# A change to a kernel

A Trainium2 kernel in raw Bass. Each change is traced through the code before it is run; then its result is given, and at the end why.

## The kernel

This version passes the check below. Parts that the changes do not touch are left out, as marked.

~~~python
from contextlib import ExitStack
import concourse.bass as bass
from concourse import mybir
F32 = mybir.dt.float32
U32 = mybir.dt.uint32
ALU = mybir.AluOpType
ACT = mybir.ActivationFunctionType
AX = mybir.AxisListType
P = 128
class Signal:
    def __init__(self, sem, per_batch):
        self.sem, self.per = sem, per_batch
    def at(self, b, k):
        return self.sem, b * self.per + k
    def all(self, b):
        return self.sem, (b + 1) * self.per
# ... lines 17 to 19 left out
    def sem(self, use):
        return self.sems[use % len(self.sems)]
    def all(self, use):
        return self.sem(use), (use // len(self.sems) + 1) * self.per
# ... lines 24 to 37 left out
def adaln_kernel(nc, ins, out, counts):
    pe, act, dve, pool, sp = nc.tensor, nc.scalar, nc.vector, nc.gpsimd, nc.sync
    B, S, D = ins["L0_attn_x"].shape
    TT, KD = S // P, D // P
# ... lines 42 to 44 left out
    E, _, HR = ins["L0_ffn_ew1"].shape
    KR = HR // P
    INTER = ins["L1_attn_W_in"].shape[1] // 2
    KI = INTER // P
    NST = ins["L1_attn_A_log"].shape[1]
    DTR = ins["L1_attn_W_dt"].shape[0]
    KC = ins["L1_attn_conv_w"].shape[1]
    PAD = KC - 1
    DH = ins["w1_T"].shape[1]
# ... lines 54 to 60 stand in the diff
    SA, CA, GA, SB_, CB, GB = range(NMOD)
    def scratch(name, shape):
# ... lines 63 to 68 stand in the diff
        return weights.rearrange("(k p) n -> p k n", p=P)
    def over_partitions(vector):
        return vector.partition_broadcast(P)
    x_in_v, x_mid_v, out_v = map(token_tiles, (ins["L0_attn_x"], x_mid, out))
    with ExitStack() as top:
        def signal(name, per_batch=1):
            return Signal(top.enter_context(nc.semaphore(name)), per_batch)
        def buffer_signal(name, buffers, per_use=16):
            return BufferSignal([top.enter_context(nc.semaphore(f"{name}{i}")) for i in range(buffers)], per_use)
        def sb_in(stack):
            return lambda name, shape, dt=F32: stack.enter_context(nc.sbuf_tensor(name, shape, dt))
        keep = sb_in(top)
        banks = [top.enter_context(nc.psum_tensor(f"bank{i}", [P, 512], F32)) for i in range(8)]
        ident = keep("ident", [P, P])
        minus_half = keep("minus_half", [P, TT])
        mod_T = keep("mod_T", [P, 2, B, NMOD * KD])
        w_in = keep("w_in", [P, KD, 2 * INTER])
        w_x = keep("w_x", [P, KI, NBC])
        w_dt = keep("w_dt", [DTR, INTER])
        w_out = keep("w_out", [P, KI, D])
        conv_w = keep("conv_w", [P, KC, KI])
        conv_b = keep("conv_b", [P, KI])
# ... lines 91 to 97 stand in the diff
            def __init__(self, name, sb):
                self.stat6 = sb(f"{name}_stat6", [P, TT, 6])
# ... lines 100 to 130 stand in the diff
            return i
        def products(out_, lhs, rhs, nk):
            for k in range(nk):
                i = pe.matmul(out_, lhs(k), rhs(k), start=(k == 0), stop=(k == nk - 1))
            return i
        def token_products(bank, n, lhs, rhs, nk):
            for j in range(2):
                t = 2 * n + j
                i = products(bank[:, j * D:(j + 1) * D], lambda k: lhs(k)[:, t * P:(t + 1) * P], rhs, nk)
            return i
        def pair_of(tile, n):
            return tile[:, 2 * n:2 * n + 2, :]
        def bank_pair(bank):
            return bank[:, :].rearrange("p (t d) -> p t d", t=2)
        def mod_col(layer, b, which, k):
            j = which * KD + k
            return mod_T[:, layer, b, j:j + 1]
        consts_made = signal("consts_made")
# ... lines 149 to 152 left out
        mod_stored = signal("mod_stored", 32)
        qk_weights_in, hid_weights_in = signal("qk_weights_in"), signal("hid_weights_in")
# ... lines 155 to 161 stand in the diff
            w_qk = sb("w_qk", [P, KD, HID])
            w_hid = sb("w_hid", [P, KD, 2 * HID])
# ... lines 164 to 167 left out
            w_up = sb("w_up", [P, E, KD, HR])
# ... lines 169 to 176 left out
            iota_e = sb("iota_e", [P, E])
            xA = [sb(f"xA{i}", [P, TT, D]) for i in range(3)]
            rowsA = [sb(f"rowsA{i}", [P, 4, D]) for i in range(3)]
            norm1, norm2, norm3 = Norm("norm1", sb), Norm("norm2", sb), Norm("norm3", sb)
# ... lines 181 to 250 left out
            def att_emptied(b, n):
                before, m = att_order[att_place[b, n] - 4]
                return ATT[m][0].at(before, ATT[m][1])
            def ffn_emptied(b, n):
                before, m = ffn_order[ffn_place[b, n] - 4]
# ... lines 256 to 259 left out
            def setup_sync():
# ... lines 261 to 286 left out
                sp.dma_start(a_neg[:, :, :], ins["L1_attn_A_log"].rearrange("(k p) n -> p k n", p=P)).then_inc(a_log_in.sem, 16)
                sp.dma_start(w_in[:, :, :], k_tiles(ins["L1_attn_W_in"])).then_inc(ssm_weights_in.sem, 16)
                sp.dma_start(w_x[:, :, :], k_tiles(ins["L1_attn_W_x"])).then_inc(ssm_weights_in.sem, 16)
                sp.dma_start(w_dt[:, :], ins["L1_attn_W_dt"]).then_inc(ssm_weights_in.sem, 16)
                sp.dma_start(w_out[:, :, :], k_tiles(ins["L1_attn_W_out"])).then_inc(ssm_weights_in.sem, 16)
                sp.dma_start(conv_w[:, :, :], ins["L1_attn_conv_w"]).then_inc(ssm_weights_in.sem, 16)
                sp.dma_start(conv_b[:, :], ins["L1_attn_conv_b"]).then_inc(ssm_weights_in.sem, 16)
                sp.dma_start(b_dt[:, :], ins["L1_attn_b_dt"]).then_inc(ssm_weights_in.sem, 16)
                sp.dma_start(d_skip[:, :], ins["L1_attn_D"]).then_inc(ssm_weights_in.sem, 16)
                for j, name in enumerate(("w1_s", "w2_s", "h1_s", "h2_s")):
                    sp.dma_start(sc_in[:, j, :], ins[f"L1_ffn_{name}"]).then_inc(mlp_scales_in.sem, 16)
# ... lines 298 to 313 stand in the diff
            def setup_tensor():
                pe.wait_ge(consts_made.sem, 2)
                pe.wait_ge(*c_act_made.all(0))
                for l in range(2):
                    for k in range(KD):
                        o = (l * KD + k) * B
                        i = pe.transpose(banks[0][:, o:o + B], c_act[:, l, k * P:(k + 1) * P], ident[0:B, 0:B])
                i.then_inc(cT_turned.sem, 1)
                pe.wait_ge(*cT_made.all(0))
                for l in range(2):
                    pe.wait_ge(*wmod_in[l].all(0))
                    for c in range(3):
                        bank = banks[1 + 3 * l + c]
# ... lines 327 to 329 left out
                for l in range(2):
                    bank = banks[6 + l]
# ... lines 332 to 334 left out
            def setup_vector():
# ... lines 336 to 348 left out
                for which in (GA, GB):
# ... lines 350 to 359 left out
                    dve.tensor_tensor(r, sgn[:, :, :], mag[:, :, :], ALU.mult).then_inc(mod_step.sem, 1)
                    done += 6
                for l in range(2):
                    dve.wait_ge(modT_turned.sem, l + 1)
                    dve.tensor_copy(mod_T[:, l, :, :].rearrange("p b j -> p j b"),
                                    banks[6 + l][:, 0:NMOD * KD * B].rearrange("p (j b) -> p j b", b=B)).then_inc(modT_made.sem, 1)
            def decay_rates_scalar():
                act.wait_ge(a_log_in.sem, 16)
                act.activation(a_neg[:, :, :], a_neg[:, :, :], ACT.Exp).then_inc(a_exped.sem, 1)
# ... lines 369 to 374 stand in the diff
                yield x1_at(b) - 60
                if b >= 3:
# ... lines 377 to 381 left out
                sp.dma_start(rowsA[b % 3][:, 0:3, :], mod_rows[0, b, 0:3].partition_broadcast(P)).then_inc(rowsA_in.sem(b), 16)
                sp.dma_start(rowsA[b % 3][:, 3:4, :], mod_rows[0, b, GB:GB + 1].partition_broadcast(P)).then_inc(rowsA_in.sem(b), 16)
            def att_vector(b):
# ... lines 385 to 387 left out
                norm_stats(norm1, b, x)
                yield x1 - 20
                if b:
# ... lines 391 to 397 stand in the diff
                dve.tensor_tensor(h_tok[:, :, :], xhatA[:, :, :], row_of(b, CA).broadcast_to([P, TT, D]), ALU.mult
                                  ).then_inc(h_step.sem, 1)
                yield x1 - 16
                dve.wait_ge(*h_step.at(b, 1))
                dve.tensor_tensor(h_tok[:, :, :], h_tok[:, :, :], row_of(b, SA).broadcast_to([P, TT, D]), ALU.add
# ... lines 403 to 422 left out
                for d in range(KH):
                    bank = att_bank(b, 14 + d)
# ... lines 425 to 439 left out
                for n in range(2):
                    bank = att_bank(b, 18 + n)
                    hp, xp = pair_of(h_tok, n), pair_of(x, n)
# ... lines 443 to 445 left out
                    dve.tensor_tensor(hp, hp, bank_pair(bank), ALU.add).then_inc(wo_added.sem, 1)
                    dve.wait_ge(*wo_added.at(b, n + 1))
                    dve.tensor_tensor(hp, hp, row_of(b, GA).broadcast_to([P, 2, D]), ALU.mult).then_inc(wo_gated.sem, 1)
                    dve.wait_ge(*wo_gated.at(b, n + 1))
                    dve.tensor_tensor(xp, xp, hp, ALU.add).then_inc(x1_made.sem, 1)
            def att_pool(b):
                x1 = x1_at(b)
                yield x1 - 23
                norm_rstd(norm1, b)
# ... lines 455 to 461 stand in the diff
                                   ).then_inc(hb_made.sem, 1)
                for t in range(TT):
# ... lines 464 to 467 left out
                    pool.tensor_tensor(k_tok[:, t, :], k_tok[:, t, :], os_rows[:, 1, 0, :], ALU.mult).then_inc(k_scaled.sem, 1)
# ... lines 469 to 472 left out
            def att_scalar(b):
                x1 = x1_at(b)
                for k in range(KD):
                    bank = att_bank(b, k)
# ... lines 477 to 486 left out
                for j in range(2 * KH):
                    d, half = divmod(j, 2)
                    bank = att_bank(b, 6 + j)
# ... lines 490 to 497 left out
                for d in range(KH):
                    bank = att_bank(b, 14 + d)
                    yield x1 + 16.5 + 1.8 * d
                    act.wait_ge(*sim_neg.at(b, d + 1))
                    act.activation(bank[:, :], bank[:, :], ACT.Exp, bias=smax[:, d:d + 1], scale=1.0 / S,
                                   accum_out=esum[:, d:d + 1]).then_inc(sim_exp.sem, 1)
            def att_tensor(b):
                x1 = x1_at(b)
                def tile(n):
                    if att_place[b, n] >= 4:
# ... lines 508 to 514 stand in the diff
                pe.wait_ge(*nT_made.all(b))
                if b == 0:
                    pe.wait_ge(qk_weights_in.sem, 6 * 16)
                for t in range(TT):
                    yield x1 + 2 + t
                    products(tile(2 + t)[:, :], lambda k: nT[:, k, t * P:(t + 1) * P], lambda k: w_qk[:, k, :], KD
# ... lines 521 to 523 left out
                for j in range(2 * KH):
                    d, half = divmod(j, 2)
# ... lines 526 to 550 left out
            def ffn_vector(b):
# ... lines 552 to 604 left out
                for m in range(KS):
                    bank = ffn_bank(b, 4 + 2 * m)
# ... lines 607 to 612 left out
                for e in range(E):
                    for n in range(2):
                        bank = ffn_bank(b, down_tile[e] + n)
# ... lines 616 to 632 left out
            def ffn_scalar(b):
                x1 = x1_at(b)
                for k in range(KD):
                    bank = ffn_bank(b, k)
# ... lines 637 to 640 left out
                    act.activation(fT[b % 2][:, k, :], bank[:, :], ACT.Identity, bias=mod_col(0, b, SB_, k),
                                   scale=mod_col(0, b, CB, k)).then_inc(fT_made.sem, 1)
                bank = ffn_bank(b, 2)
# ... lines 644 to 647 left out
                for m in range(KS):
                    bank = ffn_bank(b, 3 + 2 * m)
# ... lines 650 to 656 left out
                for n in range(2):
                    bank = ffn_bank(b, 11 + n)
# ... lines 659 to 663 left out
                for e in range(E):
                    for m in range(KR):
                        bank = ffn_bank(b, up_tile[e] + m)
# ... lines 667 to 672 left out
                        act.activation(e_act[:, e % 2, m, :], bank[:, :], ACT.Gelu).then_inc(up_act.sem, 1)
            def ffn_tensor(b):
                x1 = x1_at(b)
                f = fT[b % 2]
                def tile(n):
                    if ffn_place[b, n] >= 4:
                        pe.wait_ge(*ffn_emptied(b, n))
                    return ffn_bank(b, n)
# ... lines 681 to 687 stand in the diff
                pe.wait_ge(*fT_made.all(b))
                if b == 0:
                    pe.wait_ge(shared_weights_in.sem, 5 * 16)
                bank = tile(2)
                for t in range(TT):
                    i = products(bank[:, t * E:(t + 1) * E], lambda k: f[:, k, t * P:(t + 1) * P], lambda k: w_router[:, k, :], KD)
# ... lines 694 to 735 left out
            sp.wait_ge(ssm_weights_in.sem, 8 * 16)
            sp.wait_ge(mlp_scales_in.sem, 5 * 16)
            nc.all_engine_barrier()
        with ExitStack() as stack:
            sb = sb_in(stack)
            normB, normM = Norm("normB", sb), Norm("normM", sb)
# ... lines 742 to 753 stand in the diff
            gate = sb("gate", [P, KI, S])
            dt = sb("dt", [P, KI, S])
            tokB = dt[:, 0:2, :].rearrange("p a (t d) -> p (a t) d", d=D)
# ... lines 757 to 763 stand in the diff
            h_w = sb("h_w", [P, HW, KF, P])
            xM = [sb(f"xM{i}", [P, TT, D]) for i in range(2)]
            gbM = [sb(f"gbM{i}", [P, D]) for i in range(2)]
            f0, f1 = sb("f0", [P, KF, S]), sb("f1", [P, KF, S])
            xhatM = f1[:, 0:2, :].rearrange("p a (t d) -> p (a t) d", d=D)
            hTM = f1[:, 2:4, :]
            silu_w = sb("silu_w", [P, 2, S])
            tokM = sb("tokM", [P, 2, D])
            xB_in, gaB_in = buffer_signal("xB_in", 2), buffer_signal("gaB_in", 2)
            pad_made = signal("pad_made")
            b_turned, hT_made = signal("b_turned", KD), signal("hT_made", KD)
            raw_done, raw_made = signal("raw_done", KI), signal("raw_made", KI)
            tap_made, h_made = signal("tap_made", KI * KC), signal("h_made", KI)
            gate_done, gate_made = signal("gate_done", KI), signal("gate_made", KI)
# ... lines 778 to 788 stand in the diff
            up1_done, up2_done, silu_made, up_made = (signal(n, KF) for n in ("up1_done", "up2_done", "silu_made", "up_made"))
            h_done, h_act = signal("h_done", 2 * KF), signal("h_act", 2 * KF)
            last_done, last_scaled, out_made = signal("last_done", 2), signal("last_scaled", 2), signal("out_made", 2)
# ... lines 792 to 824 stand in the diff
                if b:
                    pool.wait_ge(*summed.all(b - 1))
                    pool.nop(nofuse=True)
# ... lines 828 to 854 stand in the diff
                dve.wait_ge(*xB_in.all(b))
                norm_stats(normB, b, x)
                yield at0 + 5
                if b:
                    dve.wait_ge(*summed.all(b - 1))
                norm_apply(normB, b, x, xhatB)
                for c in range(KI):
                    o = cv[:, c % 2, :]
                    yield at0 + 15 + 3 * c
                    dve.wait_ge(*raw_made.at(b, c + 1))
# ... lines 865 to 871 left out
                    for tap in range(1, KC):
                        dve.wait_ge(*tap_made.at(b, c * KC + tap))
                        dve.scalar_tensor_tensor(out=o, in0=raw[:, c, tap:tap + S], scalar=conv_w[:, tap, c:c + 1], in1=o,
                                                 op0=ALU.mult, op1=ALU.add).then_inc(tap_made.sem, 1)
                for n in range(KI // 2):
                    pair = slice(2 * n, 2 * n + 2)
                    yield at0 + 40 + 4 * n
                    dve.wait_ge(*sp_ln.at(b, n + 1))
                    dve.wait_ge(*relu_made.at(b, 2 * n + 2))
                    dve.tensor_tensor(dt[:, pair, :], sp_t[:, :, 0, :], sp_t[:, :, 1, :], ALU.add).then_inc(dt_made.sem, 1)
# ... lines 882 to 925 stand in the diff
                        dve.wait_ge(*out_stored.all(b - 2))
                    dve.tensor_tensor(pair_of(xM[b % 2], n), tp, xp_, ALU.add).then_inc(xM_made.sem, 1)
            def ssm_scalar(b):
                at0 = T_B * b
# ... lines 930 to 947 stand in the diff
                    if b and c == 0:
                        act.wait_ge(*so_done.all(b - 1))
                    act.activation(hcv[:, c, :], cv[:, c % 2, :], ACT.Silu, bias=conv_b[:, c:c + 1]).then_inc(h_made.sem, 1)
# ... lines 951 to 963 stand in the diff
                        act.activation(sp_t[:, j, 0, :], bank[:, :], ACT.Abs, bias=b_dt[:, c:c + 1]).then_inc(abs_made.sem, 1)
                        act.activation(sp_t[:, j, 1, :], bank[:, :], ACT.Relu, bias=b_dt[:, c:c + 1]).then_inc(relu_made.sem, 1)
                    act.wait_ge(*abs_made.at(b, 2 * n + 2))
# ... lines 967 to 1008 stand in the diff
                    yield at0 + 12 + c
                    pe.wait_ge(*hT_made.all(b))
                    products(tile(KD + c)[:, :], lambda k: w_in[:, k, c * P:(c + 1) * P], lambda k: hT[:, k, :], KD
                             ).then_inc(raw_done.sem, 1)
                for c in range(KI):
                    yield at0 + 16 + c
                    products(tile(KD + KI + c)[:, :], lambda k: w_in[:, k, INTER + c * P:INTER + (c + 1) * P],
                             lambda k: hT[:, k, :], KD).then_inc(gate_done.sem, 1)
                yield at0 + 31
                pe.wait_ge(*h_made.all(b))
                products(tile(KD + 2 * KI)[0:NBC, :], lambda k: w_x[:, k, :], lambda k: hcv[:, k, :], KI).then_inc(xp_done.sem, 1)
                for c in range(KI):
                    yield at0 + 35 + c
# ... lines 1022 to 1039 stand in the diff
                yield T_B * b + 20
                if b == 0:
# ... lines 1042 to 1044 left out
                yield T_B * (b + 1) + 1
                if b >= 2:
                    sp.wait_ge(*g3_made.all(b - 2))
                sp.dma_start(gbM[b % 2][:, :], mod_rows[1, b, GB].partition_broadcast(P)).then_inc(gbM_in.sem(b), 16)
# ... lines 1049 to 1060 left out
            def mlp_vector(b):
                at0, x = T_B * (b + 1), xM[b % 2]
# ... lines 1063 to 1092 left out
            def mlp_scalar(b):
                at0 = T_B * (b + 1)
                for k in range(KD):
                    yield at0 + 11 + k
                    act.wait_ge(*m_turned.at(b, k + 1))
                    act.activation(hTM[:, k, :], mlp_bank(b, k)[:, :], ACT.Identity, bias=mod_col(1, b, SB_, k),
                                   scale=mod_col(1, b, CB, k)).then_inc(mT_made.sem, 1)
                for m in range(KF):
# ... lines 1101 to 1106 left out
                    if b == 0 and m == 0:
                        act.wait_ge(mlp_scales_in.sem, 5 * 16)
                    act.activation(silu_w[:, m % 2, :], mlp_bank(b, KD + 2 * m)[:, :], ACT.Silu, scale=sc_in[:, 0, m:m + 1]
                                   ).then_inc(silu_made.sem, 1)
                for i in range(2 * KF):
                    layer, m = divmod(i, KF)
                    yield pair_at(b, i // 2) + 7 + i % 2
                    act.wait_ge(*h_done.at(b, i + 1))
                    act.activation((f1, f0)[layer][:, m, :], mlp_bank(b, HID_TILE + i)[:, :], ACT.Gelu,
                                   scale=sc_in[:, 2 + layer, m:m + 1]).then_inc(h_act.sem, 1)
# ... lines 1117 to 1127 stand in the diff
                    yield at0 + 13 + 4.3 * m
                    if m == 0:
# ... lines 1130 to 1132 left out
                    products(tile(KD + 2 * m)[:, :], lambda k: w1[:, k, m * P:(m + 1) * P], lambda k: hTM[:, k, :], KD
# ... lines 1134 to 1192 left out
~~~

## The check

Each version is built for the chip and then run in the instruction-level simulator with its race detector on. The run must end, and the outputs must be finite and agree with the reference within bounds. A version can fail by a data race, a semaphore race, a deadlock, NaN or inf, wrong values, a read of memory that it has not written, or a refusal by the build. The simulator fills memory that was never written with NaN and refuses most reads of bytes that still belong to an earlier tile. The race detector takes semaphore waits and drains, with what follows from them, as order. Queue order serves between TensorE's matmuls and transposes, except in the row-tile case below; on another engine it does not order a compute instruction's write after an earlier compute instruction's read, whatever the distance. It also counts as data races, when nothing orders them, two engines on one PSUM bank and 32-partition quadrant, reads included; two matmuls from different row tiles of one tiling mode into one bank and quadrant; and two Pool instructions in which different Q7 cores both read or both write the same 16 partitions, the cores being counted from each operand's start partition. A wait on an engine's compute instruction covers its earlier compute instructions. Most reads of SBUF or PSUM bytes last written under another tensor's name are refused, padding included.

## Change 1, to the kernel above

~~~diff
--- before.py
+++ after.py
@@ -54,7 +54,7 @@
     KF = DH // P
     HC = KI // 2
     HALVES = KI // HC
-    STEPS = NST * HALVES
+    STEPS = NST * KI
     NBC = DTR + 2 * NST
     EPS = 1e-5
     NMOD = 6
@@ -63,6 +63,7 @@
         return nc.dram_tensor(name, shape, F32, kind="Internal").ap()
     mod_rows = scratch("mod_rows", (2, B, NMOD, D))
     x_mid = scratch("x_mid", (B, S, D))
+    bc_rows = scratch("bc_rows", (2, 2, NST, S))
     def token_tiles(dram):
         return dram.rearrange("b (t p) d -> b p t d", p=P)
     def k_tiles(weights):
@@ -91,7 +92,7 @@
         b_dt = keep("b_dt", [P, KI])
         d_skip = keep("d_skip", [P, KI])
         a_neg = keep("a_neg", [P, KI, NST])
-        pick = keep("pick", [NBC, 2 * NST])
+        skip_diag = keep("skip_diag", [P, KI, P])
         s3_row = keep("s3_row", [P, D])
         sc_in = keep("sc_in", [P, 4, KF])
         class Norm:
@@ -100,31 +101,28 @@
                 self.stat = sb(f"{name}_stat", [P, TT, 2])
                 self.veps = sb(f"{name}_veps", [P, TT])
                 self.rstd = sb(f"{name}_rstd", [P, TT])
-                self.halves_made = signal(f"{name}_halves_made")
-                self.stat_made = signal(f"{name}_stat_made")
-                self.veps_made = signal(f"{name}_veps_made")
+                self.step = signal(f"{name}_step", 4)
                 self.rstd_made = signal(f"{name}_rstd_made")
-                self.xhat_made = signal(f"{name}_xhat_made")
         def norm_stats(norm, b, x):
             for t in range(TT):
                 i = dve.bn_stats(norm.stat6[:, t, :], x[:, t, :])
-            i.then_inc(norm.halves_made.sem, 1)
-            dve.wait_ge(*norm.halves_made.all(b))
+            i.then_inc(norm.step.sem, 1)
+            dve.wait_ge(*norm.step.at(b, 1))
             dve.nop(nofuse=True)
             for t in range(TT):
                 i = dve.bn_aggr(norm.stat[:, t, :], norm.stat6[:, t, :])
-            i.then_inc(norm.stat_made.sem, 1)
-            dve.wait_ge(*norm.stat_made.all(b))
-            dve.tensor_scalar(norm.veps[:, :], norm.stat[:, :, 1], EPS, None, ALU.add).then_inc(norm.veps_made.sem, 1)
+            i.then_inc(norm.step.sem, 1)
+            dve.wait_ge(*norm.step.at(b, 2))
+            dve.tensor_scalar(norm.veps[:, :], norm.stat[:, :, 1], EPS, None, ALU.add).then_inc(norm.step.sem, 1)
         def norm_rstd(norm, b):
-            pool.wait_ge(*norm.veps_made.all(b))
+            pool.wait_ge(*norm.step.at(b, 3))
             pool.tensor_tensor(norm.rstd[:, :], norm.veps[:, :], minus_half[:, :], ALU.pow).then_inc(norm.rstd_made.sem, 1)
         def norm_apply(norm, b, x, xhat):
             dve.wait_ge(*norm.rstd_made.all(b))
             for t in range(TT):
                 i = dve.tensor_scalar(xhat[:, t, :], x[:, t, :], norm.stat[:, t, 0:1], norm.rstd[:, t:t + 1],
                                       ALU.subtract, ALU.mult)
-            i.then_inc(norm.xhat_made.sem, 1)
+            i.then_inc(norm.step.sem, 1)
         def turn_tokens(bank, src, k):
             for t in range(TT):
                 i = pe.transpose(bank[:, t * P:(t + 1) * P], src[:, t, k * P:(k + 1) * P], ident[:, :])
@@ -155,7 +153,7 @@
         wo_weights_in, shared_weights_in = signal("wo_weights_in"), signal("shared_weights_in")
         expert_weights_in, ssm_weights_in = signal("expert_weights_in"), signal("ssm_weights_in")
         a_log_in, a_exped, a_made = signal("a_log_in"), signal("a_exped"), signal("a_made")
-        mlp_scales_in = signal("mlp_scales_in")
+        diag_made, mlp_scales_in = signal("diag_made"), signal("mlp_scales_in")
         joined = signal("joined")
         with ExitStack() as stack:
             sb = sb_in(stack)
@@ -298,16 +296,12 @@
                 sp.dma_start(s3_row[:, :], over_partitions(ins["L1_ffn_w3_s"])).then_inc(mlp_scales_in.sem, 16)
             MOD_STEPS = 4 + 2 * 6
             def setup_pool():
+                pool.memset(minus_half[:, :], -0.5)
+                pool.iota(iota_e[:, :], pattern=[[1, E]], base=0, channel_multiplier=0, allow_small_or_imprecise_dtypes=True)
                 pool.memset(ident[:, :], 0.0).then_inc(consts_made.sem, 1)
                 pool.wait_ge(consts_made.sem, 1)
                 pool.affine_select(out=ident[:, :], in_=ident[:, :], compare_op=ALU.not_equal, fill=1.0, base=0,
                                    pattern=[[-1, P]], channel_multiplier=1).then_inc(consts_made.sem, 1)
-                pool.memset(minus_half[:, :], -0.5)
-                pool.iota(iota_e[:, :], pattern=[[1, E]], base=0, channel_multiplier=0, allow_small_or_imprecise_dtypes=True)
-                pool.memset(pick[:, :], 0.0).then_inc(consts_made.sem, 1)
-                pool.wait_ge(consts_made.sem, 3)
-                pool.affine_select(out=pick[:, :], in_=pick[:, :], compare_op=ALU.not_equal, fill=1.0, base=-DTR,
-                                   pattern=[[-1, 2 * NST]], channel_multiplier=1).then_inc(consts_made.sem, 1)
             def setup_scalar():
                 act.wait_ge(*c_in.all(0))
                 act.activation(c_act[:, :, :], c_tok[:, :, :], ACT.Silu).then_inc(c_act_made.sem, 1)
@@ -369,6 +363,10 @@
             def decay_rates_vector():
                 dve.wait_ge(*a_exped.all(0))
                 dve.tensor_scalar(a_neg[:, :, :], a_neg[:, :, :], -1.0, None, ALU.mult).then_inc(a_made.sem, 1)
+                dve.wait_ge(ssm_weights_in.sem, 8 * 16)
+                for c in range(KI):
+                    i = dve.tensor_scalar(skip_diag[:, c, :], ident[:, :], d_skip[:, c:c + 1], None, ALU.mult)
+                i.then_inc(diag_made.sem, 1)
             def row_of(b, which):
                 return rowsA[b % 3][:, which:which + 1, :]
             def att_sync(b):
@@ -391,7 +389,7 @@
                     dve.wait_ge(*n_turned.all(b - 1))
                 norm_apply(norm1, b, x, xhatA)
                 yield x1 - 18
-                dve.wait_ge(*norm1.xhat_made.all(b))
+                dve.wait_ge(*norm1.step.all(b))
                 dve.wait_ge(*rowsA_in.all(b))
                 if b:
                     dve.wait_ge(*hb_made.all(b - 1))
@@ -455,7 +453,7 @@
                 yield x1 - 11
                 norm_rstd(norm2, b)
                 yield x1 - 4
-                pool.wait_ge(*norm2.xhat_made.all(b))
+                pool.wait_ge(*norm2.step.all(b))
                 if b == 0:
                     pool.wait_ge(wo_weights_in.sem, 2 * 16)
                 pool.tensor_tensor(h_tok[:, :, :], h_tok[:, :, :], bout_row[:, None, :].broadcast_to([P, TT, D]), ALU.add
@@ -508,7 +506,7 @@
                         pe.wait_ge(*att_emptied(b, n))
                     return att_bank(b, n)
                 yield x1
-                pe.wait_ge(*norm2.xhat_made.all(b))
+                pe.wait_ge(*norm2.step.all(b))
                 for k in range(KD):
                     turn_tokens(tile(k), xhatA, k).then_inc(n_turned.sem, 1)
                 yield x1 + 2
@@ -681,7 +679,7 @@
                 yield x1 + 44
                 if b == 0:
                     pe.wait_ge(modT_made.sem, 2)
-                pe.wait_ge(*norm3.xhat_made.all(b))
+                pe.wait_ge(*norm3.step.all(b))
                 for k in range(KD):
                     turn_tokens(tile(k), xhatF, k).then_inc(f_turned.sem, 1)
                 yield x1 + 46
@@ -742,12 +740,14 @@
             xB = [sb(f"xB{i}", [P, TT, D]) for i in range(2)]
             gaB = [sb(f"gaB{i}", [P, D]) for i in range(2)]
             RAW = KI * (PAD + S)
-            work = sb("work", [P, max(RAW + 6 * S, 5 * HC * S)])
+            BC, IN, WG = 4, 3, 3
+            work = sb("work", [P, max(RAW + 6 * S, (2 * BC + IN + WG) * S)])
             raw = work[:, 0:RAW].rearrange("p (c s) -> p c s", c=KI)
             cv = work[:, RAW:RAW + 2 * S].rearrange("p (c s) -> p c s", c=2)
             sp_t = work[:, RAW + 2 * S:RAW + 6 * S].rearrange("p (a b s) -> p a b s", a=2, b=2)
-            dA = work[:, 0:2 * HC * S].rearrange("p (a j s) -> p a j s", a=2, j=HC)
-            st = work[:, 2 * HC * S:5 * HC * S].rearrange("p (a j s) -> p a j s", a=3, j=HC)
+            bc = work[:, 0:2 * BC * S].rearrange("p (i w s) -> p i w s", i=BC, w=2)
+            d_in = work[:, 2 * BC * S:(2 * BC + IN) * S].rearrange("p (i s) -> p i s", i=IN)
+            w_st = work[:, (2 * BC + IN) * S:(2 * BC + IN + WG) * S].rearrange("p (i s) -> p i s", i=WG)
             xp = sb("xp", [NBC, S])
             hcv = sb("hcv", [P, KI, S])
             y = hcv
@@ -757,7 +757,6 @@
             u = sb("u", [P, KI, S])
             xhatB = u[:, 0:2, :].rearrange("p a (t d) -> p (a t) d", d=D)
             hT = u[:, 2:4, :]
-            bcb = sb("bcb", [P, 2, 2, S])
             w1, w2 = sb("w1", [P, KD, DH]), sb("w2", [P, KD, DH])
             w3 = sb("w3", [P, KF, D])
             HW = 4
@@ -778,11 +777,12 @@
             xp_done, xp_made = signal("xp_done"), signal("xp_made")
             dt_done, abs_made, relu_made = signal("dt_done", KI), signal("abs_made", KI), signal("relu_made", KI)
             sp_exp, sp_ln, dt_made, u_made = (signal(n, KI // 2) for n in ("sp_exp", "sp_ln", "dt_made", "u_made"))
-            edge_made, skip_made = signal("edge_made"), signal("skip_made", KI)
-            spread_done, spread_made = signal("spread_done", 2 * NST), signal("spread_made", 2 * NST)
-            dA_made, scanned, weighed, summed = (signal(n, STEPS) for n in ("dA_made", "scanned", "weighed", "summed"))
-            in_pool, in_dve = signal("in_pool", STEPS // 2), signal("in_dve", STEPS // 2)
-            y_gated, so_done, so_gated, xM_made = (signal(n, 2) for n in ("y_gated", "so_done", "so_gated", "xM_made"))
+            bc_stored, bc_in = buffer_signal("bc_stored", 2), buffer_signal("bc_in", BC)
+            y_begun = signal("y_begun", KI)
+            dA_made, in_made, scanned, weighed, summed = (signal(n, STEPS) for n in
+                                                          ("dA_made", "in_made", "scanned", "weighed", "summed"))
+            y_gated = signal("y_gated", KI)
+            so_done, so_gated, xM_made = (signal(n, 2) for n in ("so_done", "so_gated", "xM_made"))
             mlp_weights_in, gbM_in, g3_made = signal("mlp_weights_in"), buffer_signal("gbM_in", 2), signal("g3_made")
             h_in = buffer_signal("h_in", HW)
             m_turned, mT_made = signal("m_turned", KD), signal("mT_made", KD)
@@ -792,33 +792,55 @@
             out_stored = buffer_signal("out_stored", 2)
             SSM = [(hT_made, k + 1) for k in range(KD)] + [(raw_made, c + 1) for c in range(KI)]
             SSM += [(gate_made, c + 1) for c in range(KI)] + [(xp_made, 1)] + [(relu_made, c + 1) for c in range(KI)]
-            SPREAD = len(SSM)
-            SSM += [(spread_made, r + 1) for r in range(2 * NST)] + [(so_gated, n + 1) for n in range(2)]
+            SSM_RING = (5, 6, 7, 3, 4)
+            def ssm_bank(n):
+                return banks[SSM_RING[n % 5]]
+            def out_bank(n):
+                return banks[5 + n]
+            def y_bank(c):
+                return banks[3 + c % HC]
+            def state_bank(s):
+                return banks[5 + s % 3]
+            def step(s):
+                half, rest = divmod(s, NST * HC)
+                n, j = divmod(rest, HC)
+                return n, half * HC + j, half * NST + n
+            def step_of(use, j):
+                return use * HC + j
             MLP = [(mT_made, k + 1) for k in range(KD)]
             for m in range(KF):
                 MLP += [(silu_made, m + 1), (up_made, m + 1)]
             HID_TILE = len(MLP)
             MLP += [(h_act, i + 1) for i in range(2 * KF)] + [(last_scaled, n + 1) for n in range(2)]
-            def ssm_bank(b, n):
-                return banks[4 + (b * len(SSM) + n) % 4]
             def mlp_bank(b, n):
-                return banks[(b * len(MLP) + n) % 4]
-            def ssm_emptied(b, n):
-                before, m = divmod(b * len(SSM) + n - 4, len(SSM))
-                return SSM[m][0].at(before, SSM[m][1])
+                return banks[(b * len(MLP) + n) % 3]
             def mlp_emptied(b, n):
-                before, m = divmod(b * len(MLP) + n - 4, len(MLP))
+                before, m = divmod(b * len(MLP) + n - 3, len(MLP))
                 return MLP[m][0].at(before, MLP[m][1])
-            T_B = 275
+            T_B = 250
             FRONT = 50
+            STEP = 2.8
             def step_at(b, s):
-                return T_B * b + FRONT + 6.5 * s
+                return T_B * b + FRONT + STEP * s
             def ssm_sync(b):
                 yield T_B * b - 60
                 if b >= 2:
                     sp.wait_ge(*xM_made.all(b - 2))
                 sp.dma_start(xB[b % 2][:, :, :], x_mid_v[b]).then_inc(xB_in.sem(b), 16)
                 sp.dma_start(gaB[b % 2][:, :], mod_rows[1, b, GA].partition_broadcast(P)).then_inc(gaB_in.sem(b), 16)
+                yield T_B * b + 34
+                sp.wait_ge(*xp_made.all(b))
+                sp.dma_start(bc_rows[b % 2].rearrange("w n s -> (w n) s"), xp[DTR:NBC, :]).then_inc(bc_stored.sem(b), 16)
+                yield T_B * b + 37
+                sp.wait_ge(*bc_stored.all(b))
+                sp.wait_ge(*u_made.all(b))
+                for use in range(HALVES * NST):
+                    yield step_at(b, step_of(use - BC, HC) + 1)
+                    if use >= BC:
+                        sp.wait_ge(*weighed.at(b, step_of(use - BC, HC)))
+                    i = HALVES * NST * b + use
+                    sp.dma_start(bc[:, i % BC, :, :], bc_rows[b % 2, :, use % NST, :].partition_broadcast(P)
+                                 ).then_inc(bc_in.sem(i), 16)
             def ssm_pool(b):
                 at0 = T_B * b
                 yield at0
@@ -828,27 +850,16 @@
                 pool.memset(raw[:, :, 0:PAD], 0.0).then_inc(pad_made.sem, 1)
                 yield at0 + 3
                 norm_rstd(normB, b)
-                yield at0 + FRONT - 3
-                pool.wait_ge(*u_made.all(b))
-                pool.nop(nofuse=True)
-                pool.memset(dA[:, :, :, 0:1], 0.0).then_inc(edge_made.sem, 1)
                 for s in range(STEPS):
-                    n, half = divmod(s, HALVES)
-                    if s % 2 == 0:
-                        yield step_at(b, s) - 3.5
-                        pool.wait_ge(*spread_made.at(b, 2 * n + 1))
-                        if s >= 3:
-                            pool.wait_ge(*summed.at(b, s - 2))
-                        pool.tensor_tensor(st[:, s % 3, :, :], u[:, half * HC:(half + 1) * HC, :],
-                                           bcb[:, n % 2, 0:1, :].broadcast_to([P, HC, S]), ALU.mult).then_inc(in_pool.sem, 1)
-                    yv = y[:, half * HC:(half + 1) * HC, :]
-                    yield step_at(b, s) + 5
+                    n, c, use = step(s)
+                    i = HALVES * NST * b + use
+                    yield step_at(b, s) - 3
                     if s == 0:
-                        pool.wait_ge(*skip_made.all(b))
-                    if s >= HALVES:
-                        pool.wait_ge(*summed.at(b, s - HALVES + 1))
-                    pool.wait_ge(*weighed.at(b, s + 1))
-                    pool.tensor_tensor(yv, yv, st[:, s % 3, :, :], ALU.add).then_inc(summed.sem, 1)
+                        pool.wait_ge(*u_made.all(b))
+                    pool.wait_ge(*bc_in.all(i))
+                    if s >= IN:
+                        pool.wait_ge(*scanned.at(b, s - IN + 1))
+                    pool.tensor_tensor(d_in[:, s % IN, :], u[:, c, :], bc[:, i % BC, 0, :], ALU.mult).then_inc(in_made.sem, 1)
             def ssm_vector(b):
                 at0, x = T_B * b, xB[b % 2]
                 yield at0
@@ -882,44 +893,43 @@
                     dve.wait_ge(*dt_made.at(b, n + 1))
                     dve.wait_ge(*h_made.all(b))
                     dve.tensor_tensor(u[:, pair, :], dt[:, pair, :], hcv[:, pair, :], ALU.mult).then_inc(u_made.sem, 1)
+                def scan(s):
+                    bank = state_bank(s)
+                    dve.wait_ge(*in_made.at(b, s + 1))
+                    dve.wait_ge(*dA_made.at(b, s + 1))
+                    dve.tensor_tensor_scan(bank[:, :], bank[:, :], d_in[:, s % IN, :], 0.0, ALU.mult, ALU.add
+                                           ).then_inc(scanned.sem, 1)
+                def weigh(s):
+                    i = HALVES * NST * b + step(s)[2]
+                    dve.wait_ge(*scanned.at(b, s + 1))
+                    if s >= WG:
+                        dve.wait_ge(*summed.at(b, s - WG + 1))
+                    dve.tensor_tensor(w_st[:, s % WG, :], state_bank(s)[:, :], bc[:, i % BC, 1, :], ALU.mult
+                                      ).then_inc(weighed.sem, 1)
+                def gate_output(c):
+                    dve.wait_ge(*summed.at(b, (c // HC + 1) * HC * NST))
+                    dve.tensor_tensor(y[:, c, :], y_bank(c)[:, :], gate[:, c, :], ALU.mult).then_inc(y_gated.sem, 1)
                 for s in range(STEPS):
-                    n, half = divmod(s, HALVES)
-                    sv = st[:, s % 3, :, :]
-                    if s % 2:
-                        yield step_at(b, s) - 1
-                        if s == 1:
-                            dve.wait_ge(*u_made.all(b))
-                        dve.wait_ge(*spread_made.at(b, 2 * n + 1))
-                        if s >= 3:
-                            dve.wait_ge(*summed.at(b, s - 2))
-                        dve.tensor_tensor(sv, u[:, half * HC:(half + 1) * HC, :],
-                                          bcb[:, n % 2, 0:1, :].broadcast_to([P, HC, S]), ALU.mult).then_inc(in_dve.sem, 1)
                     yield step_at(b, s)
-                    if s == 0:
-                        dve.wait_ge(*edge_made.all(b))
-                    if s % 2:
-                        dve.wait_ge(*in_dve.at(b, s // 2 + 1))
-                    else:
-                        dve.wait_ge(*in_pool.at(b, s // 2 + 1))
-                    dve.wait_ge(*dA_made.at(b, s + 1))
-                    flat = sv.rearrange("p j s -> p (j s)")
-                    dve.tensor_tensor_scan(flat, dA[:, s % 2, :, :].rearrange("p j s -> p (j s)"), flat, 0.0, ALU.mult, ALU.add
-                                           ).then_inc(scanned.sem, 1)
-                    yield step_at(b, s) + 3
-                    dve.wait_ge(*scanned.at(b, s + 1))
-                    dve.wait_ge(*spread_made.at(b, 2 * n + 2))
-                    dve.tensor_tensor(sv, sv, bcb[:, n % 2, 1:2, :].broadcast_to([P, HC, S]), ALU.mult).then_inc(weighed.sem, 1)
-                yield step_at(b, STEPS) + 2
-                dve.wait_ge(*summed.all(b))
-                for n in range(2):
-                    pair = slice(2 * n, 2 * n + 2)
-                    dve.tensor_tensor(y[:, pair, :], y[:, pair, :], gate[:, pair, :], ALU.mult).then_inc(y_gated.sem, 1)
+                    scan(s)
+                    if s:
+                        yield step_at(b, s) + 0.6 * STEP
+                        weigh(s - 1)
+                    if s == HC * NST + 2:
+                        yield step_at(b, s) + 0.9 * STEP
+                        gate_output(0)
+                        gate_output(1)
+                yield step_at(b, STEPS)
+                weigh(STEPS - 1)
+                yield step_at(b, STEPS) + 1
+                gate_output(2)
+                gate_output(3)
                 for n in range(2):
                     tp, xp_ = pair_of(tokB, n), pair_of(x, n)
                     yield step_at(b, STEPS) + 9 + 4 * n
                     dve.wait_ge(*so_done.at(b, n + 1))
                     dve.wait_ge(*gaB_in.all(b))
-                    dve.tensor_tensor(tp, bank_pair(ssm_bank(b, len(SSM) - 2 + n)),
+                    dve.tensor_tensor(tp, bank_pair(out_bank(n)),
                                       gaB[b % 2][:, None, :].broadcast_to([P, 2, D]), ALU.mult).then_inc(so_gated.sem, 1)
                     dve.wait_ge(*so_gated.at(b, n + 1))
                     if b >= 2 and n == 0:
@@ -930,18 +940,18 @@
                 for k in range(KD):
                     yield at0 + 9 + k
                     act.wait_ge(*b_turned.at(b, k + 1))
-                    act.activation(hT[:, k, :], ssm_bank(b, k)[:, :], ACT.Identity, bias=mod_col(1, b, SA, k),
+                    act.activation(hT[:, k, :], ssm_bank(k)[:, :], ACT.Identity, bias=mod_col(1, b, SA, k),
                                    scale=mod_col(1, b, CA, k)).then_inc(hT_made.sem, 1)
                 for c in range(KI):
                     yield at0 + 13 + c
                     act.wait_ge(*raw_done.at(b, c + 1))
-                    act.activation(raw[:, c, PAD:], ssm_bank(b, KD + c)[:, :], ACT.Copy).then_inc(raw_made.sem, 1)
+                    act.activation(raw[:, c, PAD:], ssm_bank(KD + c)[:, :], ACT.Copy).then_inc(raw_made.sem, 1)
                 for c in range(KI):
                     yield at0 + 17 + c
                     act.wait_ge(*gate_done.at(b, c + 1))
                     if b and c == 0:
                         act.wait_ge(*y_gated.all(b - 1))
-                    act.activation(gate[:, c, :], ssm_bank(b, KD + KI + c)[:, :], ACT.Silu).then_inc(gate_made.sem, 1)
+                    act.activation(gate[:, c, :], ssm_bank(KD + KI + c)[:, :], ACT.Silu).then_inc(gate_made.sem, 1)
                 for c in range(KI):
                     yield at0 + 21 + 3 * c
                     act.wait_ge(*tap_made.at(b, (c + 1) * KC))
@@ -951,13 +961,13 @@
                 yield at0 + 33
                 act.wait_ge(*xp_done.all(b))
                 if b:
-                    act.wait_ge(*spread_done.all(b - 1))
-                act.activation(xp[:, :], ssm_bank(b, KD + 2 * KI)[0:NBC, :], ACT.Copy).then_inc(xp_made.sem, 1)
+                    act.wait_ge(*bc_stored.all(b - 1))
+                act.activation(xp[:, :], ssm_bank(KD + 2 * KI)[0:NBC, :], ACT.Copy).then_inc(xp_made.sem, 1)
                 for n in range(KI // 2):
                     yield at0 + 36 + 4 * n
                     for j in range(2):
                         c = 2 * n + j
-                        bank = ssm_bank(b, KD + 2 * KI + 1 + c)
+                        bank = ssm_bank(KD + 2 * KI + 1 + c)
                         act.wait_ge(*dt_done.at(b, c + 1))
                         if n and j == 0:
                             act.wait_ge(*dt_made.at(b, n))
@@ -967,42 +977,27 @@
                     act.activation(sp_t[:, :, 0, :], sp_t[:, :, 0, :], ACT.Exp, scale=-1.0).then_inc(sp_exp.sem, 1)
                     act.wait_ge(*sp_exp.at(b, n + 1))
                     act.activation(sp_t[:, :, 0, :], sp_t[:, :, 0, :], ACT.Ln, bias=1.0).then_inc(sp_ln.sem, 1)
-                yield at0 + FRONT - 3
-                act.wait_ge(*u_made.all(b))
-                for c in range(KI):
-                    act.activation(y[:, c, :], hcv[:, c, :], ACT.Copy, scale=d_skip[:, c:c + 1]).then_inc(skip_made.sem, 1)
-                def spread(n, which, freed):
-                    act.wait_ge(*spread_done.at(b, 2 * n + which + 1))
-                    if n >= 2:
-                        act.wait_ge(*freed.at(b, (n - 1) * HALVES))
-                    act.activation(bcb[:, n % 2, which, :], ssm_bank(b, SPREAD + 2 * n + which)[:, :], ACT.Copy
-                                   ).then_inc(spread_made.sem, 1)
                 for s in range(STEPS):
-                    n, half = divmod(s, HALVES)
-                    if half == 0:
-                        yield step_at(b, s) - 6
-                        spread(n, 0, scanned)
-                        yield step_at(b, s) - 5
-                        spread(n, 1, weighed)
-                    yield step_at(b, s) - 4
+                    n, c, use = step(s)
+                    yield step_at(b, s) - 1.5
                     if s == 0:
-                        act.wait_ge(*edge_made.all(b))
+                        act.wait_ge(*u_made.all(b))
                         if b == 0:
                             act.wait_ge(*a_made.all(0))
-                    if s >= 2:
-                        act.wait_ge(*scanned.at(b, s - 1))
-                    for j in range(HC):
-                        c = half * HC + j
-                        i = act.activation(dA[:, s % 2, j, 1:], dt[:, c, 1:], ACT.Exp, scale=a_neg[:, c, n:n + 1])
-                    i.then_inc(dA_made.sem, 1)
+                    if s >= 3:
+                        act.wait_ge(*weighed.at(b, s - 2))
+                    act.activation(state_bank(s)[:, :], dt[:, c, :], ACT.Exp, scale=a_neg[:, c, n:n + 1]).then_inc(dA_made.sem, 1)
             def ssm_tensor(b):
                 at0 = T_B * b
                 def tile(n):
-                    if b or n >= 4:
-                        pe.wait_ge(*ssm_emptied(b, n))
-                    return ssm_bank(b, n)
+                    if n >= 5:
+                        signal_, m = SSM[n - 5]
+                        pe.wait_ge(*signal_.at(b, m))
+                    elif b and n == 0:
+                        pe.wait_ge(*so_gated.all(b - 1))
+                    return ssm_bank(n)
                 yield at0 + 8
-                pe.wait_ge(*normB.xhat_made.all(b))
+                pe.wait_ge(*normB.step.all(b))
                 for k in range(KD):
                     turn_tokens(tile(k), xhatB, k).then_inc(b_turned.sem, 1)
                 for c in range(KI):
@@ -1022,18 +1017,26 @@
                     pe.wait_ge(*xp_made.all(b))
                     products(tile(KD + 2 * KI + 1 + c)[:, :], lambda k: w_dt[:, c * P:(c + 1) * P], lambda k: xp[0:DTR, :], 1
                              ).then_inc(dt_done.sem, 1)
-                for n in range(NST):
-                    for which in range(2):
-                        r = which * NST + n
-                        yield step_at(b, n * HALVES) - 7 + which
-                        products(tile(SPREAD + 2 * n + which)[:, :],
-                                 lambda k: pick[DTR:NBC, r:r + 1].broadcast_to([2 * NST, P]),
-                                 lambda k: xp[DTR:NBC, :], 1).then_inc(spread_done.sem, 1)
+                def begin_output(c):
+                    bank = y_bank(c)
+                    if c < HC:
+                        pe.wait_ge(*u_made.all(b))
+                    else:
+                        pe.wait_ge(*y_gated.at(b, c - HC + 1))
+                    pe.matmul(bank[:, :], skip_diag[:, c, :], hcv[:, c, :], start=True, stop=False).then_inc(y_begun.sem, 1)
+                for s in range(STEPS):
+                    n, c, use = step(s)
+                    if n == 0:
+                        yield step_at(b, s) + STEP - 1
+                        begin_output(c)
+                    yield step_at(b, s) + 2 * STEP
+                    pe.wait_ge(*weighed.at(b, s + 1))
+                    pe.matmul(y_bank(c)[:, :], ident[:, :], w_st[:, s % WG, :], start=False, stop=(n == NST - 1)
+                              ).then_inc(summed.sem, 1)
                 for n in range(2):
                     yield step_at(b, STEPS) + 5 + n
                     pe.wait_ge(*y_gated.all(b))
-                    token_products(tile(len(SSM) - 2 + n), n, lambda k: y[:, k, :], lambda k: w_out[:, k, :], KI
-                                   ).then_inc(so_done.sem, 1)
+                    token_products(out_bank(n), n, lambda k: y[:, k, :], lambda k: w_out[:, k, :], KI).then_inc(so_done.sem, 1)
             def pair_at(b, p):
                 return T_B * (b + 1) + 55 + 24 * p
             def mlp_sync(b):
@@ -1117,11 +1120,11 @@
             def mlp_tensor(b):
                 at0 = T_B * (b + 1)
                 def tile(n):
-                    if b or n >= 4:
+                    if b or n >= 3:
                         pe.wait_ge(*mlp_emptied(b, n))
                     return mlp_bank(b, n)
                 yield at0 + 10
-                pe.wait_ge(*normM.xhat_made.all(b))
+                pe.wait_ge(*normM.step.all(b))
                 for k in range(KD):
                     turn_tokens(tile(k), xhatM, k).then_inc(m_turned.sem, 1)
                 for m in range(KF):
~~~

### Trace

1. Hunks in order.
- `STEPS = NST * KI`; new DRAM scratch `bc_rows` (2,2,NST,S); `pick` replaced by `skip_diag`.
- `Norm`: four signals merged into `step` (4 per batch); five readers wait `step.all(b)`.
- `diag_made` added; `setup_pool` reordered, `pick` setup removed; `decay_rates_vector` builds `skip_diag`.
- `work` recarved into `bc`, `d_in`, `w_st`; `bcb` removed; signals `bc_stored`, `bc_in`, `y_begun`, `in_made`.
- Banks: SSM ring (5,6,7,3,4), `out_bank` 5-6, `y_bank` 3-4, `state_bank` 5-7, MLP 0-2.
- `ssm_sync` stores and rebroadcasts B/C rows; Pool makes `d_in`; DVE scans in PSUM, weighs, gates; ACT writes decays into PSUM; PE sums into `y_bank`.

2. Sizes. Banks are 512 wide and take S columns, so S=512, TT=4. `bank_pair` gives D=256, KD=2. `gate_output(0..3)` gives KI=4, HC=2, HALVES=2. NST is not printed; with 16, STEPS=64, matching `T_B = 250` (50+2.8·64=229). `work` goes from at most 10·S to 14·S floats (+8 KiB at most), `bcb` frees 8 KiB, `skip_diag` adds 2 KiB; the total cannot be formed.

3. `norm.step`. Increments per batch: bn_stats 1, bn_aggr 2, veps 3, apply 4. Waits at 1, 2, 3 and `all`=4 match. All increments come from DVE, and apply follows `rstd_made`, which follows step 3. Each norm has one apply per batch in the printed calls. Counts agree.

4. `setup_pool`. `minus_half` and `iota_e` are now written before the `ident` memset, and `pool.wait_ge(consts_made.sem, 1)` covers them for later Pool work. PE waits for 2, still reachable. Any DVE wait on `consts_made` lies in omitted lines. The DVE read of `ident` for `skip_diag` follows `setup_vector`, whose `modT_turned` wait follows PE's `consts_made` wait; the call position of `decay_rates_vector` is left out. `diag_made` has no printed waiter, but `nc.all_engine_barrier()` stands between the write and the matmul read.

5. `bc_rows`. The store of batch b waits `xp_made.all(b)`; loads wait `bc_stored.all(b)`. Does store b overwrite rows still loading for b-2? `xM_made.all(b - 2)` follows every weigh of b-2, each behind its `bc_in`. ACT's rewrite of `xp` waits `bc_stored.all(b - 1)`. Both directions are ordered.

6. `bc` slots. The first four loads overlay `raw` and `cv`; `u_made.all(b)` follows `h_made`, which follows the taps. Use 4: `step_of(0, 2)`=2, so `weighed` ≥2, meaning steps 0 and 1, both readers of slot 0. Use 31: `step_of(27,2)`=56, steps 54 and 55. The Pool read of step s precedes `in_made`, scan and weigh. With 32 uses per batch, `i % BC` and the semaphore `bc_in.sem(i)` stay in step, one per slot. Row index `use % NST` equals n. Weigh's own `bc_in` order comes via `scanned`←`in_made`.

7. `d_in` and `w_st`. `d_in` sits at 8S..11S, over `sp_t` (RAW+2S..RAW+6S, about 6S..10S); Pool waits `u_made.all(b)`, after `dt_made`. s=3 rewrites slot 0 after `scanned.at(b,1)`. `weigh(3)` rewrites `w_st` slot 0 after `summed.at(b,1)`. For the next batch, `dve.wait_ge(*summed.all(b - 1))` and the Pool's equal wait guard `work` and `u`.

8. State banks. ACT at s=0 writes bank 5, last used by ring tile 10 (xp) and banks 6, 7 by tiles 11, 12; their ACT readers precede `dt_made`, hence `u_made`. s=3 rewrites bank 5 after `weighed.at(b,1)`, which is weigh 0. s=63 uses bank 5 after weigh 60. While ACT writes s+2, DVE touches s and s+1: three distinct banks. Scan and weigh take one PSUM input each, fp32 output. Initial 0.0 per scan replaces the `edge_made` zero column, so the full-width `dt[:, c, :]` is harmless. Whether the builder accepts an in-place PSUM scan is not printed.

9. Ring order. Tile n≥5 waits `SSM[n-5]`, same bank. Tile 0 of batch b waits `so_gated.all(b - 1)`, which follows all gating, weighing and `out_bank` reads, and PE's queue carries it to tiles 1-4. `out_bank` writes follow `y_gated.all(b)`, after the last weigh. MLP uses banks 0-2 with lag 3, disjoint from 3-7.

10. `y_bank` accumulation. `begin_output(0)` on bank 3 follows `u_made.all(b)`, covering the reads of tiles 13, 14. `start=True` clears only that bank, and no other matmul targets 3-4 until `begin_output(2)`, which waits `y_gated.at(b,1)`; `begin_output(3)` waits for 2. Deadlock? `gate_output(0)` runs at s=34 after `weigh(33)` and needs `summed` ≥32. Weigh 32 and 33 need `summed` 30 and 31, reachable before PE blocks at s=32. `weigh(34)` needs 32. ACT s=34 needs `weighed` 32. No cycle appears. `y[:, c]` aliases `hcv[:, c]`: c=0,1 are read by `begin_output` before summed 32; c=2,3 are written only after `summed.at(b,64)`, after their reads.

11. Back-to-back gating on DVE. `gate_output(0)` then `(1)` write disjoint columns and read different banks. `tp` in `tokB` aliases `dt`; ACT's last `dt` read precedes `dA_made`, scan, and `so_done`. The later rewrite of `dt` by batch b+1 follows through `so_gated` and DVE's own `wait_ge(*so_gated...)`, but the read of `tp` by the `xM_made` add is followed by a DVE write of `dt` in b+1: is it ordered? DVE ops issued after the add increment `normB.step`, which DVE waits on in `norm_stats(b+1)` if issued later; times are 250b+242 against 250b+250, so the wait covers it.

12. MLP interleave on PE and ACT with ring 3. Queue order comes from yield times. `up1`, `up2` of m occupy two banks; tile n waits tile n-3's consumer, issued earlier in MLP order. Pair p at 55+24p+7 with KF unprinted must fit the shorter 250 period; ACT s−1.5 needs weigh s−3 at (s−2)+0.6 steps, and weigh s needs summed s−3 at stamp s−1 steps, both earlier. Pool s at −3 needs scan s−3, earlier; SP load for use u is stamped at step 2u−5, after weigh 2u−7 at 2u−5.4, before Pool 2u. PE's `begin_output(2)` is stamped at 32+0.64 steps and `(3)` at 33.64, while the summed matmul for s=31 is stamped at 33 within the same generator, whose code order holds: summed 31, then begin 2. MLP matmuls stamped after it wait behind `y_gated` at 34.9 steps. Could DVE, between 33 and 34.9, wait on such an MLP matmul? A DVE MLP op stamped there needing a PE op merged after `begin_output(2)` would close a cycle. At at0+143..148 the MLP is in its Gelu pairs, whose consumer is ACT: ACT at pair 3, 127+7=134, and pair 4 at 158 fall outside. The merge code and `mlp_tensor` pair stamps are left out.

13. Weighing. No printed line yields a certain fault. The possible ones are a queue cycle around `begin_output(2)` or a build refusal of the PSUM scan, both resting on unprinted code. The riskiest new access is `begin_output(2)` restarting bank 3, closed by `pe.wait_ge(*y_gated.at(b, c - HC + 1))`. The forecast is a pass.

Verdict before the run: it passes the check (chance of passing: 66 in 100).

### Result

The version passed the check. It also gave the right result on a Trainium2 chip.

## Why change 1 passed

A near version failed with a data race:

~~~text
RaceCondition: Single-core race (core 0)
READ(minus_half) without proper synchronization with prior op WRITE(minus_half) which is Pool instruction #8, but this READ is only synchronized with Pool instructions through #7.
Prior Instruction I-152 :  PL Memset out=[dt.float32@minus_half_set:[[4, 128], [1, 4]]] mode=Const constant=3204448256 
Current Instruction I-155 :  PL TensorTensor wait:S[norm1_step]>=3 out=[dt.float32@norm1_rstd_set:[[4, 128], [1, 4]]] in=[dt.float32@norm1_veps_set:[[4, 128], [1, 4]], dt.float32@minus_half_set:[[4, 128], [1, 4]]] op=AluOpType.pow  update:S[norm1_rstd_made]++1
~~~

From that version to this one:

~~~diff
--- before.py
+++ after.py
@@ -297,10 +297,10 @@
             MOD_STEPS = 4 + 2 * 6
             def setup_pool():
+                pool.memset(minus_half[:, :], -0.5)
+                pool.iota(iota_e[:, :], pattern=[[1, E]], base=0, channel_multiplier=0, allow_small_or_imprecise_dtypes=True)
                 pool.memset(ident[:, :], 0.0).then_inc(consts_made.sem, 1)
                 pool.wait_ge(consts_made.sem, 1)
                 pool.affine_select(out=ident[:, :], in_=ident[:, :], compare_op=ALU.not_equal, fill=1.0, base=0,
                                    pattern=[[-1, P]], channel_multiplier=1).then_inc(consts_made.sem, 1)
-                pool.memset(minus_half[:, :], -0.5)
-                pool.iota(iota_e[:, :], pattern=[[1, E]], base=0, channel_multiplier=0, allow_small_or_imprecise_dtypes=True)
             def setup_scalar():
                 act.wait_ge(*c_in.all(0))
@@ -818,5 +818,5 @@
                 before, m = divmod(b * len(MLP) + n - 3, len(MLP))
                 return MLP[m][0].at(before, MLP[m][1])
-            T_B = 240
+            T_B = 250
             FRONT = 50
             STEP = 2.8
~~~

The weak place is `setup_pool`. In the earlier kernel `pool.memset(minus_half[:, :], -0.5)` carried no increment. It was protected by `pool.wait_ge(consts_made.sem, 3)`, the wait on the later `pick` memset. Removing `pick` removed that wait.

The near version left the `minus_half` memset after `affine_select`, with no increment or wait behind it in `setup_pool`. Its message names the pair: I-152 writes `minus_half` as Pool instruction #8, and I-155, the `pow` of `norm_rstd`, reads it. I-155 waits only on `norm1_step` ≥ 3 and is synchronized through #7, likely the `affine_select`.

This version issues the memset and the `iota` ahead of `pool.memset(ident[:, :], 0.0).then_inc(consts_made.sem, 1)`. The following `pool.wait_ge(consts_made.sem, 1)` then covers both writes for all later Pool work. The other differing line, `T_B`, sets stamps after `nc.all_engine_barrier()` and does not touch this pair.

The deciding rule is the check's: a wait on an engine's compute instruction covers its earlier compute instructions. The message shows that Pool queue order alone did not order this read after the write. The Trainium skill, "GPSIMD Engine Reference", says consecutive Pool instructions are no barrier between Q7 cores. Here both operands start at partition 0, so the same cores write and read, and harm from the near version on a chip is not run. This version gave the right result on a chip.

The trace in hindsight. Step 4 decided it by naming `pool.wait_ge(consts_made.sem, 1)`, though it did not list the removed wait for 3, and step 13 ranked `begin_output(2)` as the riskiest access.

Step 1, "five readers wait `step.all(b)`", is false: there are six (norm1, norm2 twice, norm3, normB, normM). Step 2, "from at most 10·S", is false: the old size was RAW + 6·S = 10·S + 4·PAD. Step 6 names only `raw` and `cv` under the first four loads, but slot 3 of `bc` (6·S to 8·S) also lies over `sp_t`; `u_made.all(b)` covers that too, through `dt_made`.

NST = 16 was a guess, carried into steps 6, 8, 10, 11 and 12. Steps 4, 11 and 12 rested on left-out call order and merge code.

The result settles that the in-place PSUM scan builds, the space fits, and no queue cycle forms around `begin_output(2)`.

To carry over. When a block is removed from an engine's setup in raw Bass, list the waits that go with it and check which earlier writes without an increment of their own they covered. Each such write needs a wait on an increment of its own or of a later compute instruction, or an explicit drain with what follows from it, before its first read, on the same Pool queue too.
